# Decoder block: cross-attention, self-attention and ternary-weight feed-forward in fp32

A Trainium2 kernel in raw Bass, and a series of changes to it. Each change is traced through the code, then its result is given.

The kernel runs a cross-attention phase, a self-attention phase and a feed-forward phase, passing tokens between them through the internal DRAM tensors `x1` and `x2`. Each phase is written as one program per engine that steps over units of tokens, and semaphores such as `C.pj_full`, `G.s_full` or `C.p_norm` order every hand-over between engines. Projections split fp32 operands into a high and a low F32R part and accumulate in the two PSUM buffers `PJ`, while `S`, `PT` and `PV` hold scores, transposed probabilities and attended values. In the softmax the Vector engine takes row maxima and divides by row sums, and the Scalar engine takes the exponentials. At run time `choose` selects the cross program for all four key tiles or, when `only_last` is set, for the last key tile alone.

## The inputs

The reference program's inputs, by name, type and shape:

~~~text
x: float32 [64, 64, 512]
ctx_1024: float32 [64, 512, 512]
mask_1x1xSxS2_bk1: bool [1, 1, 64, 512]
L0_xattn_W_Q: float32 [512, 512]
L0_xattn_W_K: float32 [512, 512]
L0_xattn_W_V: float32 [512, 512]
L0_xattn_W_O: float32 [512, 512]
L0_attn_Wq: float32 [512, 512]
L0_attn_bq: float32 [512]
L0_attn_Wk: float32 [512, 512]
L0_attn_bk: float32 [512]
L0_attn_Wv: float32 [512, 512]
L0_attn_bv: float32 [512]
L0_attn_Wo: float32 [512, 512]
L0_attn_bo: float32 [512]
L0_ffn_W1: float32 [2048, 512]
L0_ffn_b1: float32 [2048]
L0_ffn_W2: float32 [512, 2048]
L0_ffn_b2: float32 [512]
~~~

## The kernel

This version passes the check below. Parts that the changes do not touch are left out, as marked.

~~~python
from collections import namedtuple
from contextlib import ExitStack
import concourse.bass as bass
import concourse.mybir as mybir
F32 = mybir.dt.float32
F32R = mybir.dt.float32r
I32 = mybir.dt.int32
U8 = mybir.dt.uint8
ALU = mybir.AluOpType
ACT = mybir.ActivationFunctionType
AXIS = mybir.AxisListType
P = 128
BATCHES, SEQ, D, KEYS = 64, 64, 512, 512
HEADS = 16
DK = D // HEADS
DC = D // P
PAIRS = HEADS // 2
TOKENS = BATCHES * SEQ
FF = 4 * D
FC = FF // P
KEY_TILES = KEYS // P
SCORE_SCALE = float(DK) ** -0.5
MASKED = -1e30
LN_EPS = 1e-5
QUANT_EPS = 1e-5
Unit = namedtuple("Unit", "half off")
def later(u, n):
    return Unit(u.half, u.off + n)
def parity(u):
    return u.off % 2
def number(u):
    return u.half * 2 + u.off
def is_unit(u, n):
    return isinstance(u.half, int) and number(u) == n
def total(u, per_unit, k=0):
    return u.half * (2 * per_unit) + (per_unit * u.off + k)
def total_of_parity(u, per_unit, k=0):
    return u.half * per_unit + (per_unit * (u.off // 2) + k)
def wait(eng, sem, value):
    if not (isinstance(value, int) and value <= 0):
        eng.wait_ge(sem, value)
# ... lines 42 to 69 left out
def build(nc, x, ctx, mask, w_cross, w_self, bq, bk, bv, bo, w1, b1, w2, b2,
          out):
    x1 = nc.dram_tensor("x1", (TOKENS, D), F32, kind="Internal").ap()
    x2 = nc.dram_tensor("x2", (TOKENS, D), F32, kind="Internal").ap()
    outer = ExitStack()
    with outer:
        def sem(name):
            return outer.enter_context(nc.semaphore(name))
        def sems(name):
            return [sem(f"{name}_{i}") for i in range(2)]
        def sb(stack, name, shape, dt=F32):
            return stack.enter_context(nc.sbuf_tensor(name, shape, dt))
        PJ = [outer.enter_context(nc.psum_tensor(f"project_{i}", [P, 512], F32)) for i in range(2)]
        S = outer.enter_context(nc.psum_tensor("scores", [P, 1024], F32))
        PT = outer.enter_context(nc.psum_tensor("probs_t_psum", [P, 1024], F32))
        PV = outer.enter_context(nc.psum_tensor("attended_t", [P, 2, 512], F32))
        YB = [S[:, 0:512], S[:, 512:1024], PT[:, 0:512], PT[:, 512:1024]]
        XB = [PV[:, 0, :], PV[:, 1, :]]
# ... lines 88 to 95 left out
        var_eps = sb(outer, "var_eps", [P, 4, 1])
        rstd = sb(outer, "rstd", [P, 4, 1])
        abs_sum = sb(outer, "abs_sum", [P, 2, FC])
        abs_total = sb(outer, "abs_total", [P, 2])
        thresh = sb(outer, "thresholds", [P, 2, 2])
        row_max = sb(outer, "row_max", [P, HEADS])
        exp_bias = sb(outer, "exp_bias", [P, 2, HEADS])
        row_sum = sb(outer, "row_sum", [P, HEADS])
        row_scale = sb(outer, "row_scale", [P, HEADS])
        bq_sb = sb(outer, "bq_sb", [P, DC])
        bk_sb = sb(outer, "bk_sb", [P, DC])
        b1_sb = sb(outer, "b1_sb", [P, FC])
        with ExitStack() as st:
            q_pad = sb(st, "q_pad", [P, DC, 2, 4, 2, SEQ])
            ck_t = sb(st, "cross_k_t", [P, 2, DC, 4, P])
            cx = sb(st, "cross_x", [P, 2, 2, D])
            cxn = sb(st, "cross_x_norm", [P, 2, D])
            cxt_hi = sb(st, "cross_xt_hi", [P, DC, 4 * SEQ], F32R)
            cxt_lo = sb(st, "cross_xt_lo", [P, DC, 4 * SEQ], F32R)
            c_sp = sb(st, "cross_scores_probs", [P, 2048])
# ... lines 116 to 137 left out
        with ExitStack() as st:
# ... lines 139 to 149 left out
            sxt_lo = sb(st, "self_xt_lo", [P, DC, 4 * SEQ], F32R)
            s_p = sb(st, "self_probs", [P, 1024])
            s_pt = sb(st, "self_probs_t", [P, 1024])
            sat_hi = sb(st, "self_at_hi", [P, DC, P], F32R)
            sat_lo = sb(st, "self_at_lo", [P, DC, P], F32R)
            f_scratch = sb(st, "ff_weight_scratch", [P, 512])
            s_stages = [sq_t[:].rearrange("p a c b s -> p (a c b s)"),
                        sk_t[:].rearrange("p a c b s -> p (a c b s)"),
                        sv[:].rearrange("p a t d -> p (a t d)"),
                        sres[:].rearrange("p a t d -> p (a t d)")]
        with ExitStack() as st:
            fx = sb(st, "ff_x", [P, 2, 4, D])
            fxn = sb(st, "ff_x_norm", [P, 2, D])
# ... lines 163 to 181 left out
        class Phase:
            def __init__(self, name):
# ... lines 184 to 193 left out
                self.xt_hi = s("xt_hi")
                self.at_hi = s("at_hi")
                self.s_full = s("s_full")
                self.s_free = s("s_free")
                self.s_max = s("s_max")
                self.s_bias = s("s_bias")
                self.p_ready = s("p_ready")
                self.p_scale = s("p_scale")
                self.p_norm = s("p_norm")
                self.pt_full = s("pt_full")
                self.pt_ready = s("pt_ready")
                self.pv_done = s("pv_done")
                self.at_lo = s("at_lo")
                self.stored = [s(f"stored_{i}") for i in range(2)]
        C = Phase("cross")
# ... lines 209 to 211 left out
        G = Phase("self")
# ... lines 213 to 246 left out
        W_ORDER = (1, 0, 2, 3)
# ... lines 248 to 252 left out
        def cross_w_hi(e, n):
            e.wait_ge(w_in[n], 16)
            nc.scalar.activation(flat_w(cw_hi, W_ORDER[n]), c_stages[n], ACT.Copy) \
                .then_inc(w_hi_ready, 1)
        def cross_w_lo(e, n):
            e.wait_ge(w_hi_ready, n + 1)
            nc.vector.tensor_tensor(flat_w(cw_lo, W_ORDER[n]), c_stages[n],
                                    flat_w(cw_hi, W_ORDER[n]).bitcast(F32), ALU.subtract) \
                .then_inc(w_lo_ready, 1)
        def load_self_w(e, n):
            e.dma_start(s_stages[n], w_self[n]).then_inc(sw_in[n], 16)
        def self_w_hi(e, n):
            e.wait_ge(sw_in[n], 16)
            nc.scalar.activation(flat_w(sw_hi, n), s_stages[n], ACT.Copy).then_inc(sw_hi_ready, 1)
        def self_w_lo(e, n):
            e.wait_ge(sw_hi_ready, n + 1)
            nc.vector.tensor_tensor(flat_w(sw_lo, n), s_stages[n],
                                    flat_w(sw_hi, n).bitcast(F32), ALU.subtract) \
                .then_inc(sw_lo_ready, 1)
        def row_bias(e, ph, n, buf, groups, scores_in):
            nc.vector.reduce_max(row_max[:, 0:groups], scores_in, AXIS.X).then_inc(ph.s_max, 1)
            wait(e, ph.s_max, n(1))
            nc.vector.tensor_scalar(exp_bias[:, buf, 0:groups], row_max[:, 0:groups], -SCORE_SCALE, None,
                                    ALU.mult).then_inc(ph.s_bias, 1)
        def exponentials_of(e, ph, n, buf, groups, scores_in, probs):
            wait(e, ph.s_bias, n(1))
            width = 1024 // groups
            for g in range(groups):
                cols = slice(g * width, g * width + width)
                last = nc.scalar.activation(probs[:, cols], scores_in[:, cols], ACT.Exp,
                                            bias=exp_bias[:, buf, g:g + 1], scale=SCORE_SCALE,
                                            accum_out=row_sum[:, g:g + 1])
            last.then_inc(ph.p_ready, 1)
        def divide_by_sums(e, ph, n, groups, probs):
            wait(e, ph.p_ready, n(1))
            nc.vector.reciprocal(row_scale[:, 0:groups], row_sum[:, 0:groups]) \
                .then_inc(ph.p_scale, 1)
            wait(e, ph.p_scale, n(1))
            width = 1024 // groups
            p = probs.rearrange("p (g k) -> p g k", g=groups)
            nc.vector.tensor_tensor(
                p, p, row_scale[:, 0:groups].unsqueeze(2).to_broadcast([P, groups, width]),
                ALU.mult).then_inc(ph.p_norm, 1)
        S_UNITS, NT = TOKENS // (4 * SEQ), 2
        s_x1 = x1.rearrange("(u t p) d -> u t p d", t=NT, p=P)
        s_x2 = x2.rearrange("(u t p) d -> u t p d", t=NT, p=P)
        def load_self_x(e, v):
            wait(e, G.xn, total(v, NT, -NT))
# ... lines 301 to 308 left out
        def self_ln_normalise(e, v):
            for t in range(NT):
                nc.vector.bn_aggr(mean_var[:, t, :], stats[:, t, :]).then_inc(G.agg, 1)
            for t in range(NT):
                wait(e, G.rstd, total(v, NT, t + 1))
                nc.vector.tensor_scalar(sxn[:, t, :], sx[:, parity(v), t, :],
                                        mean_var[:, t, 0:1], rstd[:, t, :],
                                        ALU.subtract, ALU.mult).then_inc(G.xn, 1)
        class Cross:
            def __init__(self, kt):
# ... lines 319 to 329 left out
                    full, full, [n for n in full if n[0] == "O"])
                self.x = x.rearrange("(u t p) d -> u t p d", t=self.nt, p=self.tp)
                self.x1 = x1.rearrange("(u t p) d -> u t p d", t=self.nt, p=self.tp)
                self.ctx = (ctx.rearrange("(u b) k p n -> u b k p n", b=self.b)[:, :, 3]
                            if kt == 1 else ctx)
                self.attended_t = lambda t: PV[:, t, 0:DC * self.tp].rearrange("p (c s) -> p c s", c=DC)
                self.tile_of = (lambda q: q // 2) if two else (lambda q: 0)
        def cross_sync(e, K):
            def load_ctx(v):
                wait(e, ctx_lo_ready, total(v, 1, -1))
                for j in range(4):
                    e.dma_start(ctx_raw[:, parity(v), j, :, :].rearrange("p c k -> p (c k)"),
                                K.ctx[number(v), j]).then_inc(ctx_in[parity(v)], 16)
# ... lines 343 to 346 left out
            def step(u, kind):
# ... lines 348 to 354 left out
                else:
                    bank, before = K.banks.at(later(u, -1), "V3", "last_but_one")
                    e.wait_ge(C.pj_free[bank], before + 1)
                    load_self_w(e, 2)
                    for i in range(2):
# ... lines 360 to 385 left out
        def cross_pe(e, K):
# ... lines 387 to 390 left out
            def k_proj(u, v, m):
                bank = begin(u, f"K{m}")
                if m == 0:
                    wait(e, ctx_lo_ready, total(v, 1, 1))
                w = slice(m * P, m * P + P)
                split_products(e, PJ[bank][:], [
                    (cw_hi[:, 1, c, w], cw_lo[:, 1, c, w],
                     ctx_hi[:, parity(v), :, c, :], ctx_lo[:, parity(v), :, c, :])
                    for c in range(DC)]).then_inc(C.pj_full[bank], 1)
# ... lines 400 to 405 left out
            def x_transpose(u, v, t):
                bank = begin(u, f"X{t}")
                wait(e, C.xn, total(v, K.nt, t + 1))
                for c in range(DC):
                    last = nc.tensor.transpose(PJ[bank][:, c * P:c * P + P],
                                               cxn[:, t, c * P:c * P + P], ident[:])
                last.then_inc(C.pj_full[bank], 1)
            def q_proj(u, n):
                bank = begin(u, f"Q{n}")
                if n == 0:
                    for t in range(K.nt):
                        b, before = K.banks.at(u, f"X{t}")
                        wait(e, C.pj_free[b], before + 1)
                for i in range(2):
                    w = slice((2 * n + i) * P, (2 * n + i + 1) * P)
                    last = split_products(e, PJ[bank][:, 256 * i:256 * i + K.tokens], [
                        (cw_hi[:, 0, c, w], cw_lo[:, 0, c, w],
                         cxt_hi[:, c, 0:K.tokens], cxt_lo[:, c, 0:K.tokens]) for c in range(DC)])
                last.then_inc(C.pj_full[bank], 1)
            def scores(u, q):
                wait(e, C.s_free, total(u, 4, q))
                n = K.kt * P
                for i in range(PAIRS // K.kt):
                    pair = i if K.kt == 1 else q * (PAIRS // K.kt) + i
                    batch = q if K.kt == 1 else 0
                    keys = (ck_t[:, parity(u), pair // 2, q, :] if K.kt == 1 else
                            ck_t[:, parity(u), pair // 2, :, :].rearrange("p j k -> p (j k)"))
                    last = nc.tensor.matmul(
                        S[:, i * n:(i + 1) * n],
                        q_pad[:, pair // 2, pair % 2, batch, :, :].rearrange("p a s -> p (a s)"),
                        keys, start=True, stop=True)
                last.then_inc(C.s_full, 1)
            def transposes(u, q):
                wait(e, C.pt_ready, total(u, 4, q))
                wait(e, C.p_norm, total(u, 4, q + 1))
                for i in range(8):
                    last = nc.tensor.transpose(PT[:, i * P:i * P + P], c_p[:, i * P:i * P + P],
                                               ident[:])
                last.then_inc(C.pt_full, 1)
            def attend(u, q):
                t = K.tile_of(q)
                if q == 0 or t != K.tile_of(q - 1):
                    wait(e, C.at_lo, total(u, K.nt, t + 1 - K.nt))
                wait(e, C.pt_ready, total(u, 4, q + 1))
                for i in range(HEADS // K.kt):
                    head = i if K.kt == 1 else q * (HEADS // K.kt) + i
                    rows = slice(DK * (head % 4), DK * (head % 4) + DK)
                    col = (head // 4) * K.tp + (SEQ * (q % 2) if K.kt == 1 else 0)
                    for k in range(K.kt):
                        at = ((i // 2) * K.kt + k) * P + SEQ * (head % 2)
                        last = nc.tensor.matmul(
                            PV[rows, t, col:col + SEQ],
                            cv[:, parity(u), q if K.kt == 1 else k, DK * head:DK * head + DK],
                            c_pt[:, at:at + SEQ], start=(k == 0), stop=(k == K.kt - 1))
                last.then_inc(C.pv_done, 1)
            def o_proj(u, t, kind):
# ... lines 462 to 466 left out
            def step(u, kind):
# ... lines 468 to 471 left out
                else:
                    bank, before = K.banks.at(later(u, -1), "Q1",
                                              "last_but_one" if kind == "last" else "full")
                e.wait_ge(C.pj_free[bank], before + 1)
                scores(u, 0)
                if is_unit(u, 0):
# ... lines 478 to 517 left out
                else:
                    o_proj(u, K.nt - 1, kind)
            first = Unit(0, 0)
            e.wait_ge(w_lo_ready, 1)
            for m in range(4):
                k_proj(None, first, m)
            e.wait_ge(pads_ready, 2)
            for t in range(K.nt):
                x_transpose(None, first, t)
            e.wait_ge(w_lo_ready, 2)
            q_proj(None, 0)
            q_proj(None, 1)
            e.wait_ge(w_lo_ready, 3)
# ... lines 531 to 533 left out
            for bank in range(2):
                e.wait_ge(C.pj_free[bank], K.banks.drained(bank, K.units))
            e.nop().then_inc(cross_w_used, 1)
        def cross_act(e, K):
            def full(u, name, kind="full"):
                bank, before = K.banks.at(u, name, kind)
                wait(e, C.pj_full[bank], before + 1)
                return bank
            def keys_out(u, v, m):
                bank = full(u, f"K{m}")
                nc.scalar.activation(ck_t[:, parity(v), m, :, :].rearrange("p j k -> p (j k)"),
                                     PJ[bank][:], ACT.Copy).then_inc(C.pj_free[bank], 1)
            def x_hi(u, v, t):
                bank = full(u, f"X{t}")
                nc.scalar.activation(
                    cxt_hi[:, :, t * P:t * P + K.tp],
                    PJ[bank][:].rearrange("p (c s) -> p c s", c=DC)[:, :, 0:K.tp],
                    ACT.Copy).then_inc(C.xt_hi, 1)
            def a_hi(u, t):
                wait(e, C.pv_done, total(u, 4, 4 // K.nt * (t + 1)))
                nc.scalar.activation(cat_hi[:, :, 0:K.tp], K.attended_t(t), ACT.Copy) \
                    .then_inc(C.at_hi, 1)
            def queries_out(u, n):
                bank = full(u, f"Q{n}")
                chunks = PJ[bank][:].rearrange("p (i b s) -> p i b s", i=2, s=SEQ)
                for r in range(4):
                    rows = slice(DK * r, DK * r + DK)
                    last = nc.scalar.activation(
                        q_pad[rows, 2 * n:2 * n + 2, r // 2, 0:K.b, r % 2, :],
                        chunks[rows, :, 0:K.b, :], ACT.Copy)
                last.then_inc(C.pj_free[bank], 1)
            def exponentials(u, q):
                exponentials_of(e, C, lambda k: total(u, 4, q + k), q % 2, PAIRS // K.kt, c_s[q % 2],
                                c_p)
            def probs_t_out(u, q):
                wait(e, C.pt_full, total(u, 4, q + 1))
                wait(e, C.pv_done, total(u, 4, q))
                nc.scalar.activation(c_pt[:], PT[:], ACT.Copy).then_inc(C.pt_ready, 1)
            def split_ctx(v):
                wait(e, ctx_in[parity(v)], total_of_parity(v, 64, 64))
                nc.scalar.activation(ctx_hi[:, parity(v)].rearrange("p j c k -> p (j c k)"),
                                     ctx_raw[:, parity(v)].rearrange("p j c k -> p (j c k)"),
                                     ACT.Copy).then_inc(ctx_hi_ready, 1)
            def step(u, kind):
                more, ahead = kind != "last", kind == "full"
# ... lines 579 to 615 left out
            keys_out(None, first, 1)
            cross_w_hi(e, 2)
            keys_out(None, first, 2)
            keys_out(None, first, 3)
            for t in range(K.nt):
                x_hi(None, first, t)
            e.wait_ge(pads_ready, 1)
            queries_out(None, 0)
            cross_w_hi(e, 3)
            queries_out(None, 1)
            split_ctx(later(first, 1))
            run_steps(e, K.units, step)
        def cross_dve(e, K):
            def full(u, name, kind="full"):
                bank, before = K.banks.at(u, name, kind)
                wait(e, C.pj_full[bank], before + 1)
                return bank
            def ln_statistics(v):
                wait(e, C.x_in[parity(v)], total_of_parity(v, 16 * K.nt, 16 * K.nt))
                for t in range(K.nt):
                    nc.vector.bn_stats(stats[0:K.tp, t, :], cx[0:K.tp, parity(v), t, :]) \
                        .then_inc(C.stats, 1)
            def ln_normalise(v):
                for t in range(K.nt):
                    nc.vector.bn_aggr(mean_var[0:K.tp, t, :], stats[0:K.tp, t, :]) \
                        .then_inc(C.agg, 1)
                for t in range(K.nt):
                    wait(e, C.rstd, total(v, K.nt, t + 1))
                    nc.vector.tensor_scalar(cxn[0:K.tp, t, :], cx[0:K.tp, parity(v), t, :],
                                            mean_var[0:K.tp, t, 0:1], rstd[0:K.tp, t, :],
                                            ALU.subtract, ALU.mult).then_inc(C.xn, 1)
            def x_lo(u, v, t):
                bank = full(u, f"X{t}")
                wait(e, C.xt_hi, total(v, K.nt, t + 1))
                nc.vector.tensor_tensor(
                    cxt_lo[:, :, t * P:t * P + K.tp],
                    PJ[bank][:].rearrange("p (c s) -> p c s", c=DC)[:, :, 0:K.tp],
                    cxt_hi[:, :, t * P:t * P + K.tp].bitcast(F32),
                    ALU.subtract).then_inc(C.pj_free[bank], 1)
            def a_lo(u, t):
                wait(e, C.at_hi, total(u, K.nt, t + 1))
                nc.vector.tensor_tensor(cat_lo[:, :, 0:K.tp], K.attended_t(t),
                                        cat_hi[:, :, 0:K.tp].bitcast(F32),
                                        ALU.subtract).then_inc(C.at_lo, 1)
            def values_out(u, v, j):
                bank = full(u, f"V{j}")
                nc.vector.tensor_copy(cv[:, parity(v), j, :], PJ[bank][:]) \
                    .then_inc(C.pj_free[bank], 1)
            groups, n_keys = PAIRS // K.kt, K.kt * P
            def maxima(u, q):
                rows = lambda a: a[:].rearrange("p (g k) -> p g k", g=groups)
                wait(e, C.s_full, total(u, 4, q + 1))
                nc.vector.tensor_tensor(
                    rows(c_s[q % 2]), rows(S),
                    mask_bias[:, KEYS - n_keys:KEYS].unsqueeze(1).to_broadcast([P, groups, n_keys]),
                    ALU.add).then_inc(C.s_free, 1)
                wait(e, C.s_free, total(u, 4, q + 1))
                row_bias(e, C, lambda k: total(u, 4, q + k), q % 2, groups, rows(c_s[q % 2]))
            def divide(u, q):
                divide_by_sums(e, C, lambda k: total(u, 4, q + k), groups, c_p)
            def residual(u, t, kind):
                bank = full(u, f"O{t}", kind)
                nc.vector.tensor_tensor(cx[0:K.tp, parity(u), t, :], PJ[bank][0:K.tp, :],
                                        cx[0:K.tp, parity(u), t, :], ALU.add) \
                    .then_inc(C.pj_free[bank], 1)
            def split_ctx(v):
                wait(e, ctx_hi_ready, total(v, 1, 1))
                flat = lambda a: a[:, parity(v)].rearrange("p j c k -> p (j c k)")
                nc.vector.tensor_tensor(flat(ctx_lo), flat(ctx_raw), flat(ctx_hi).bitcast(F32),
                                        ALU.subtract).then_inc(ctx_lo_ready, 1)
            def step(u, kind):
                more, ahead = kind != "last", kind == "full"
# ... lines 688 to 737 left out
                    residual(u, K.nt - 1, kind)
            first = Unit(0, 0)
            split_ctx(first)
            ln_statistics(first)
            e.wait_ge(C.stats, K.nt)
            cross_w_lo(e, 1)
            e.wait_ge(pads_ready, 2)
            ln_normalise(first)
            cross_w_lo(e, 2)
            for t in range(K.nt):
                x_lo(None, first, t)
            values_out(None, first, 0)
            values_out(None, first, 1)
# ... lines 751 to 755 left out
            run_steps(e, K.units, step)
        def rstd_of(e, agg, eps, done, v, per, rows):
            for t in range(per):
                wait(e, agg, total(v, per, t + 1))
# ... lines 760 to 765 left out
            def step(u, kind):
                more, ahead = kind != "last", kind == "full"
                if more:
                    rstd_of(e, C.agg, C.eps, C.rstd, later(u, 1), K.nt, K.tp)
            rstd_of(e, C.agg, C.eps, C.rstd, Unit(0, 0), K.nt, K.tp)
            run_steps(e, K.units, step)
        F_UNITS, FT, LEAD = TOKENS // (4 * P), 4, 2
        f_x2 = x2.rearrange("(u t p) d -> u t p d", t=FT, p=P)
        f_out = out.rearrange("(u t p) d -> u t p d", t=FT, p=P)
        W_SUMS = PV[:, 0, 0:2]
# ... lines 776 to 784 left out
        def ff_ln_normalise(e, v, t):
            wait(e, f_rstd, total(v, FT, t + 1))
            wait(e, xb_full, total(v, FT, t - 1))
            nc.vector.tensor_scalar(fxn[:, t % 2, :], fx[:, parity(v), t, :],
                                    mean_var[:, t, 0:1], rstd[:, t, :],
                                    ALU.subtract, ALU.mult).then_inc(f_xn, 1)
        def ff_x_transpose(e, v, t):
            wait(e, xb_free, total(v, FT, t - 1))
# ... lines 793 to 797 left out
        def ff_x_hi(e, v, t):
            wait(e, xb_full, total(v, FT, t + 1))
            nc.scalar.activation(fxt_hi[parity(v)][:, :, t * P:t * P + P],
                                 XB[t % 2].rearrange("p (c s) -> p c s", c=DC),
                                 ACT.Copy).then_inc(fxt_hi_ready, 1)
        def ff_x_lo(e, v, t):
            wait(e, fxt_hi_ready, total(v, FT, t + 1))
            nc.vector.tensor_tensor(fxt_lo[parity(v)][:, :, t * P:t * P + P],
                                    XB[t % 2].rearrange("p (c s) -> p c s", c=DC),
                                    fxt_hi[parity(v)][:, :, t * P:t * P + P].bitcast(F32),
                                    ALU.subtract).then_inc(xb_free, 1)
        LAST_TILE, ALL_TILES = Cross(1), Cross(KEY_TILES)
        block = outer.enter_context(nc.Block())
        s_full_uses = ["Q0", "Q1", "K0", "K1", "V0", "V1", "X0", "O0", "X1", "O1"]
        SB = Banks(["X0", "X1", "Q0", "Q1", "K0", "K1", "V0", "V1", "Y0", "Y1"], s_full_uses,
                   [n for n in s_full_uses if n[0] != "X"], [n for n in s_full_uses if n[0] == "O"])
        by_batch = lambda a: a[:].rearrange("p c (b s) -> p b c s", s=SEQ)
        s_attended_t = lambda t: (PV[:, :, 256 * t:256 * t + 256]
                                  .rearrange("p b (c s) -> p b c s", s=SEQ))
        SLOT = [(pair % 2) * 4 + pair // 2 for pair in range(PAIRS)]
        def self_sync(e):
            def step(u, kind):
                if kind == "full":
                    load_self_x(e, later(u, 2))
                elif kind == "last":
                    bank, before = SB.at(later(u, -1), "V1", "last_but_one")
                    wait(e, G.pj_free[bank], before + 1)
                    for i in range(2):
                        e.wait_ge(G.stored[i], 16 * NT * (S_UNITS // 2 - 1))
                    e.dma_start(b2_sb[:], b2.unsqueeze(0).to_broadcast([P, D])) \
                        .then_inc(ff_bias_in, 16)
                    for n in range(2):
                        for t in range(FT):
                            e.dma_start(fx[:, n, t, :], f_x2[n, t]).then_inc(fx_in[n], 16)
                if not is_unit(u, 0):
                    store(later(u, -1), 1, "last_but_one" if kind == "last" else "full")
                store(u, 0, kind)
                if kind == "last":
                    store(u, 1, kind)
            def store(u, t, kind):
                bank, before = SB.at(u, f"O{t}", kind)
                wait(e, G.pj_free[bank], before + 1)
                e.dma_start(s_x2[number(u), t], sres[:, parity(u), t, :]) \
                    .then_inc(G.stored[parity(u)], 16)
            for n, src in enumerate((w1, w2)):
                e.dma_start(w_raw[:, n].rearrange("p k n -> p (k n)"), src).then_inc(fw_in[n], 16)
            run_steps(e, S_UNITS, step)
            for i in range(2):
                e.wait_ge(G.stored[i], 16 * NT * S_UNITS // 2)
        def self_pe(e):
            def begin(u, name, kind="full"):
                bank, before = SB.at(u, name, kind)
                wait(e, G.pj_free[bank], before)
                return bank
            def x_transpose(u, v, t, name=None):
                bank = begin(u, name or f"X{t}")
                wait(e, G.xn, total(v, NT, t + 1))
                for c in range(DC):
                    last = nc.tensor.transpose(PJ[bank][:, c * P:c * P + P],
                                               sxn[:, t, c * P:c * P + P], ident[:])
                last.then_inc(G.pj_full[bank], 1)
# ... lines 859 to 868 left out
                bank = begin(u, f"V{t}", kind)
                rows = slice(t * P, t * P + P)
                split_products(e, PJ[bank][:], [
                    (sxt_hi[:, c, rows], sxt_lo[:, c, rows], sw_hi[:, 2, c, :], sw_lo[:, 2, c, :])
                    for c in range(DC)], before_last).then_inc(G.pj_full[bank], 1)
            def scores(u, t):
                wait(e, G.p_ready, total(u, NT, t))
                for c in range(DC):
                    for b in range(2):
                        for r in range(4):
                            rows, half = slice(DK * r, DK * r + DK), SEQ * (r % 2)
                            col = SLOT[2 * c + r // 2] * P + b * SEQ
                            last = nc.tensor.matmul(S[half:half + SEQ, col:col + SEQ],
                                                    sq_t[rows, parity(u), c, 2 * t + b, :],
                                                    sk_t[rows, parity(u), c, 2 * t + b, :],
                                                    start=True, stop=True)
                last.then_inc(G.s_full, 1)
            def transposes(u, t):
                wait(e, G.pt_ready, total(u, NT, t))
                wait(e, G.p_norm, total(u, NT, t + 1))
                for i in range(8):
                    last = nc.tensor.transpose(PT[:, i * P:i * P + P], s_p[:, i * P:i * P + P],
                                               ident[:])
                last.then_inc(G.pt_full, 1)
            def attend_waits(u, t):
                wait(e, G.at_lo, total(u, NT, t - 1))
                wait(e, G.pt_ready, total(u, NT, t + 1))
            def attend(u, t):
                for b in range(2):
                    keys = slice(SEQ * b, SEQ * b + SEQ)
                    for head in range(HEADS):
                        rows = slice(DK * (head % 4), DK * (head % 4) + DK)
                        col = (t * DC + head // 4) * SEQ
                        at = SLOT[head // 2] * P + SEQ * (head % 2)
                        last = nc.tensor.matmul(
                            PV[rows, b, col:col + SEQ],
                            sv[keys, parity(u), t, DK * head:DK * head + DK],
                            s_pt[keys, at:at + SEQ], start=True, stop=True)
                last.then_inc(G.pv_done, 1)
            def o_proj(u, t, kind):
# ... lines 909 to 913 left out
            def step(u, kind):
                more = kind != "last"
                scores(u, 0)
                if is_unit(u, 0):
                    e.wait_ge(sw_lo_ready, 4)
                    for bank in range(2):
                        e.wait_ge(G.pj_free[bank], SB.drained(bank))
                else:
                    o_proj(later(u, -1), 1, "last_but_one" if kind == "last" else "full")
# ... lines 923 to 972 left out
        def self_act(e):
            def full(u, name, kind="full"):
                bank, before = SB.at(u, name, kind)
                wait(e, G.pj_full[bank], before + 1)
                return bank
            def x_hi(u, v, t, name=None):
                bank = full(u, name or f"X{t}")
                nc.scalar.activation(sxt_hi[:, :, t * P:t * P + P],
                                     PJ[bank][:].rearrange("p (c s) -> p c s", c=DC),
                                     ACT.Copy).then_inc(G.xt_hi, 1)
            def a_hi(u, kind):
                full(u, "O0", kind)
# ... lines 985 to 987 left out
            def qk_out(u, v, name, kind="full"):
# ... lines 989 to 991 left out
                for i in range(2):
                    last = nc.scalar.activation(
                        dst[:, parity(v), 2 * n + i, :, :].rearrange("p b s -> p (b s)"),
                        PJ[bank][:, 256 * i:256 * i + 256], ACT.Identity,
                        bias=bias[:, 2 * n + i:2 * n + i + 1])
                last.then_inc(G.pj_free[bank], 1)
            def exponentials(u, t):
                exponentials_of(e, G, lambda k: total(u, NT, t + k), t, HEADS, S, s_p)
            def probs_t_out(u, t):
                wait(e, G.pt_full, total(u, NT, t + 1))
                wait(e, G.pv_done, total(u, NT, t))
                nc.scalar.activation(s_pt[:], PT[:], ACT.Copy).then_inc(G.pt_ready, 1)
            def magnitudes(u, first, last):
                if not (is_unit(u, 0) or is_unit(u, 1)):
# ... lines 1006 to 1009 left out
                for n in range(first, last):
                    wait(e, fw_summed, w * FC + n)
                    nc.scalar.activation(f_scratch[:], w_raw[:, w, n, :], ACT.Abs,
                                         accum_out=abs_sum[:, w, n:n + 1]).then_inc(fw_summed, 1)
            def step(u, kind):
                v, more = later(u, 1), kind != "last"
                exponentials(u, 0)
                magnitudes(u, 0, 3)
                if more:
                    qk_out(u, v, "Q0", kind)
                    qk_out(u, v, "Q1", kind)
                magnitudes(u, 3, 6)
                probs_t_out(u, 0)
                exponentials(u, 1)
                if more:
                    qk_out(u, v, "K0", kind)
                magnitudes(u, 6, 9)
                magnitudes(u, 9, 12)
                probs_t_out(u, 1)
                magnitudes(u, 12, 16)
                if kind == "full":
                    x_hi(u, later(u, 2), 0)
                a_hi(u, kind)
                if kind == "full":
                    x_hi(u, later(u, 2), 1)
                if kind == "last":
                    for t in range(2):
                        ff_x_hi(e, Unit(0, 0), t)
# ... lines 1038 to 1049 left out
        def self_dve(e):
            def full(u, name, kind="full"):
                bank, before = SB.at(u, name, kind)
                wait(e, G.pj_full[bank], before + 1)
                return bank
            def x_lo(u, v, t, name=None):
                bank = full(u, name or f"X{t}")
                wait(e, G.xt_hi, total(v, NT, t + 1))
                nc.vector.tensor_tensor(sxt_lo[:, :, t * P:t * P + P],
                                        PJ[bank][:].rearrange("p (c s) -> p c s", c=DC),
                                        sxt_hi[:, :, t * P:t * P + P].bitcast(F32),
                                        ALU.subtract).then_inc(G.pj_free[bank], 1)
            def a_hi(u):
                wait(e, G.pv_done, total(u, NT, 1))
# ... lines 1064 to 1069 left out
            def keys_out(u, v, kind="full"):
                bank = full(u, "K1", kind)
                for i in range(2):
                    last = nc.vector.tensor_scalar(
                        sk_t[:, parity(v), 2 + i, :, :].rearrange("p b s -> p (b s)"),
                        PJ[bank][:, 256 * i:256 * i + 256], bk_sb[:, 2 + i:3 + i], None, ALU.add)
                last.then_inc(G.pj_free[bank], 1)
            def values_out(u, v, t, kind="full"):
                bank = full(u, f"V{t}", kind)
                nc.vector.tensor_tensor(sv[:, parity(v), t, :], PJ[bank][:], bv_sb[:],
                                        ALU.add).then_inc(G.pj_free[bank], 1)
            def maxima(u, t):
                wait(e, G.s_full, total(u, NT, t + 1))
                row_bias(e, G, lambda k: total(u, NT, t + k), t, HEADS,
                         S[:].rearrange("p (g k) -> p g k", g=HEADS))
            def divide(u, t):
                divide_by_sums(e, G, lambda k: total(u, NT, t + k), HEADS, s_p[:])
            def residual(u, t, kind):
                bank = full(u, f"O{t}", kind)
                if t == 0:
                    wait(e, G.res, total(u, NT, NT))
                nc.vector.tensor_tensor(sres[:, parity(u), t, :], PJ[bank][:],
                                        sres[:, parity(u), t, :], ALU.add) \
                    .then_inc(G.pj_free[bank], 1)
            def ternary(k, waits):
                for w in range(2):
# ... lines 1096 to 1175 left out
        def self_pool(e):
            def residuals(v):
                wait(e, G.x_in[parity(v)], total_of_parity(v, 16 * NT, 16 * NT))
                wait(e, G.stored[parity(v)], total_of_parity(v, 16 * NT))
                for t in range(NT):
                    e.tensor_tensor(sres[:, parity(v), t, :], sx[:, parity(v), t, :], bo_sb[:],
                                    ALU.add).then_inc(G.res, 1)
            def step(u, kind):
                if kind != "last":
                    residuals(later(u, 1))
                if kind == "full":
                    rstd_of(e, G.agg, G.eps, G.rstd, later(u, 2), NT, P)
            rstd_of(e, G.agg, G.eps, G.rstd, Unit(0, 0), NT, P)
            rstd_of(e, G.agg, G.eps, G.rstd, Unit(0, 1), NT, P)
            e.wait_ge(self_bias_in, 80)
            e.wait_ge(sw_lo_ready, 4)
            residuals(Unit(0, 0))
            run_steps(e, S_UNITS, step)
        def ff_sync(e):
            def step(u, kind):
                if kind == "full":
                    w = later(u, 2)
                    wait(e, f_xn, total(u, FT, FT))
                    wait(e, f_res, total(u, FT, FT))
                    for t in range(FT):
                        e.dma_start(fx[:, parity(w), t, :], f_x2[number(w), t]) \
                            .then_inc(fx_in[parity(w)], 16)
                for t in range(FT):
                    wait(e, y_new[t], total(u, 1, 1))
                    e.dma_start(f_out[number(u), t], fres[:, parity(u), t, :]) \
                        .then_inc(f_stored[parity(u)], 16)
# ... lines 1207 to 1236 left out
            def step(u, kind):
                v, more = later(u, 1), kind != "last"
                for m in range(FC):
                    if m + LEAD < FC:
                        hidden(u, m + LEAD)
                    elif more:
                        hidden(v, m + LEAD - FC)
                    contract(u, m)
                    if more and m in (3, 5, 7, 9):
                        ff_x_transpose(e, v, (m - 3) // 2)
# ... lines 1247 to 1260 left out
            def step(u, kind):
                v, more = later(u, 1), kind != "last"
                for m in range(FC):
                    if m + LEAD < FC:
                        relu(u, m + LEAD)
                    elif more:
                        relu(v, m + LEAD - FC)
                    if more and m in (3, 5, 7, 9):
                        ff_x_hi(e, v, (m - 3) // 2)
# ... lines 1270 to 1322 left out
            def step(u, kind):
                if kind != "last":
                    rstd_of(e, f_agg, f_eps, f_rstd, later(u, 1), FT, P)
                    residuals(later(u, 1))
# ... lines 1327 to 1330 left out
        def choose(e, program):
            e.wait_ge(flag_ready, 1)
            only_last = e.value_load(flag_i[0:1, 0:1], min_val=0, max_val=1)
            with e.If(only_last):
                program(e, LAST_TILE)
                e.nop()
            with e.Else():
                program(e, ALL_TILES)
                e.nop()
        @block.sync
        def _(e):
            m = mask.rearrange("a b s k -> (a b s) k")
            for half in range(2):
                e.dma_start(mask_u8[SEQ * half:SEQ * half + SEQ, :], m).then_inc(mask_in, 16)
            load_cross_w(e, 0)
            choose(e, cross_sync)
# ... lines 1347 to 1349 left out
        def _(e):
            e.memset(ident[:], 0.0).then_inc(const_ready, 1)
            e.memset(ones[:], 1.0).then_inc(const_ready, 1)
            e.memset(minus_half[:], -0.5).then_inc(const_ready, 1)
            e.memset(ln_eps[:], LN_EPS).then_inc(const_ready, 1)
            e.wait_ge(const_ready, 4)
            e.affine_select(out=ident[:], in_=ident[:], compare_op=ALU.not_equal, fill=1.0, base=0,
                            pattern=[[-1, P]], channel_multiplier=1).then_inc(const_ready, 1)
            e.memset(q_pad[:].rearrange("p c a b h s -> p (c a b h s)"), 0.0).then_inc(pads_ready, 1)
            e.memset(cxn[:].rearrange("p t d -> p (t d)"), 0.0).then_inc(pads_ready, 1)
            choose(e, cross_pool)
            self_pool(e)
            ff_pool(e)
        @block.scalar
        def _(e):
# ... lines 1365 to 1369 left out
        def _(e):
# ... lines 1371 to 1373 left out
            nc.vector.reduce_sum(counts[:, 0:1], mask_f, AXIS.X)
            nc.vector.reduce_sum(counts[:, 1:2], mask_f[:, 0:KEYS - P], AXIS.X).then_inc(mask_step, 1)
            e.wait_ge(mask_step, 2)
            nc.vector.tensor_scalar(counts[:, 2:3], counts[:, 0:1], -1.0, float(KEYS),
                                    ALU.mult, ALU.add).then_inc(mask_step, 1)
            e.wait_ge(mask_step, 3)
            nc.vector.reciprocal(counts[:, 3:4], counts[:, 2:3]).then_inc(mask_step, 1)
            e.wait_ge(mask_step, 4)
            nc.vector.tensor_scalar(counts[:, 2:3], counts[:, 3:4], 0.0, None, ALU.mult) \
# ... lines 1383 to 1409 left out
def kernel(x, ctx_1024, mask_1x1xSxS2_bk1, L0_xattn_W_Q, L0_xattn_W_K, L0_xattn_W_V, L0_xattn_W_O,
# ... lines 1411 to 1436 left out
    args = [nc.dram_tensor(f"in_{n}", v.shape, mybir.dt.from_np(v.dtype), kind="ExternalInput").ap()
            for n, v in arrays.items()]
    out = nc.dram_tensor("out", (TOKENS, D), F32, kind="ExternalOutput").ap()
# ... lines 1440 to 1443 left out
~~~

## The check

Each version is built for the chip and then run in the instruction-level simulator with its race detector on. The run must end, and the outputs must be finite and agree with the reference within bounds. A version can fail by a data race (a PSUM bank conflict among them), a semaphore race, a deadlock, NaN or inf, wrong values, a read of memory that it has not written, or a refusal by the build. The simulator fills memory that was never written with NaN and refuses most reads of bytes that still belong to an earlier tile.

## Change 1, to the kernel above

~~~diff
--- before.py
+++ after.py
@@ -619,7 +619,6 @@
             keys_out(None, first, 3)
             for t in range(K.nt):
                 x_hi(None, first, t)
-            e.wait_ge(pads_ready, 1)
             queries_out(None, 0)
             cross_w_hi(e, 3)
             queries_out(None, 1)
~~~

The change deletes the `e.wait_ge(pads_ready, 1)` that stood in `cross_act` before the first `queries_out`, so that wait no longer directly precedes the first writes to `q_pad`. Two things are to be checked: whether the GPSIMD memset of `q_pad` is ordered before `queries_out` by the remaining waits on `C.pj_full`, and whether no later ACT instruction depends on the deleted wait for its own ordering.

On the GPSIMD queue the memset of `q_pad` makes the first increment of `pads_ready` and the memset of `cxn` the second. `cross_pe` keeps `e.wait_ge(pads_ready, 2)` between its four `k_proj` calls and the first `x_transpose`. `q_proj(None, 0)` follows on the same TensorE queue, and its last matmul carries `last.then_inc(C.pj_full[bank], 1)`. On ACT, `queries_out(None, 0)` begins with `full(u, f"Q{n}")`, which waits for that use of the bank. The chain of memset, `pads_ready` at 2, `q_proj` and `C.pj_full` puts the zeros of `q_pad` before ACT's writes.

After the deleted line ACT issues `queries_out(None, 0)`, `cross_w_hi(e, 3)`, `queries_out(None, 1)` and `split_ctx(later(first, 1))`. `cross_w_hi` waits for 16 on `w_in[n]`, the second `queries_out` waits for Q1 on `C.pj_full`, and `split_ctx` waits for 64 on `ctx_in[parity(v)]`. Each has its own wait for what it reads. ACT's queue is first-in first-out, so the Q0 wait also keeps all of them behind the memset.

Verdict: it passes the check.

Result: the version passed the check.

## Change 2, to the kernel above

~~~diff
--- before.py
+++ after.py
@@ -521,7 +521,7 @@
             e.wait_ge(w_lo_ready, 1)
             for m in range(4):
                 k_proj(None, first, m)
-            e.wait_ge(pads_ready, 2)
+            e.wait_ge(pads_ready, 1)
             for t in range(K.nt):
                 x_transpose(None, first, t)
             e.wait_ge(w_lo_ready, 2)
@@ -619,7 +619,6 @@
             keys_out(None, first, 3)
             for t in range(K.nt):
                 x_hi(None, first, t)
-            e.wait_ge(pads_ready, 1)
             queries_out(None, 0)
             cross_w_hi(e, 3)
             queries_out(None, 1)
~~~

The change lowers the `pads_ready` wait in `cross_pe` from 2 to 1 and deletes the one in `cross_act` before the first `queries_out`. Two things are to be checked: whether both memsets, of `q_pad` and of `cxn`, are ordered before the first accesses that need them through `C.xn` and `C.pj_full`, and whether `ident` is complete before the first `x_transpose` reads it.

`cross_dve` keeps `e.wait_ge(pads_ready, 2)` ahead of `ln_normalise(first)`, whose `tensor_scalar` writes `cxn[0:K.tp, t, :]` and increments `C.xn`. `x_transpose` reads all 128 partitions of `cxn` and waits on `C.xn` for `total(v, K.nt, t + 1)`, which is 1 for the first tile. `C.xn` reaches 1 only after the Vector engine has seen both memsets done, so the memset of `cxn` precedes the Vector write and the TensorE read.

`q_proj` stands behind `x_transpose` on the TensorE queue. Its increment of `C.pj_full` is what `full(u, f"Q{n}")` waits for before `queries_out` writes `q_pad`, so that memset is covered too.

`ident` is finished by `affine_select`, with both memsets behind it on the GPSIMD queue. By the Trainium skill, page "GPSIMD Engine Reference", a core starts the next instruction when its own share of the previous one is finished, and an instruction completes when all eight cores have. `pads_ready` at 1 therefore means every core has written its share of `ident`, and that wait precedes the first transpose.

Verdict: it passes the check.

Result: the version passed the check.

## Change 3, to the kernel above

This one passes the check and is taken as given; a later change starts from it.

~~~diff
--- before.py
+++ after.py
@@ -153,6 +153,7 @@
             sat_hi = sb(st, "self_at_hi", [P, DC, P], F32R)
             sat_lo = sb(st, "self_at_lo", [P, DC, P], F32R)
             f_scratch = sb(st, "ff_weight_scratch", [P, 512])
+            s_d = sb(st, "self_scores_shifted", [P, 1024])
             s_stages = [sq_t[:].rearrange("p a c b s -> p (a c b s)"),
                         sk_t[:].rearrange("p a c b s -> p (a c b s)"),
                         sv[:].rearrange("p a t d -> p (a t d)"),
@@ -197,7 +198,9 @@
                 self.s_free = s("s_free")
                 self.s_max = s("s_max")
                 self.s_bias = s("s_bias")
+                self.s_shifted = s("s_shifted")
                 self.p_ready = s("p_ready")
+                self.p_sum = s("p_sum")
                 self.p_scale = s("p_scale")
                 self.p_norm = s("p_norm")
                 self.pt_full = s("pt_full")
@@ -872,7 +875,7 @@
                     (sxt_hi[:, c, rows], sxt_lo[:, c, rows], sw_hi[:, 2, c, :], sw_lo[:, 2, c, :])
                     for c in range(DC)], before_last).then_inc(G.pj_full[bank], 1)
             def scores(u, t):
-                wait(e, G.p_ready, total(u, NT, t))
+                wait(e, G.s_shifted, total(u, NT, t))
                 for c in range(DC):
                     for b in range(2):
                         for r in range(4):
@@ -996,7 +999,9 @@
                         bias=bias[:, 2 * n + i:2 * n + i + 1])
                 last.then_inc(G.pj_free[bank], 1)
             def exponentials(u, t):
-                exponentials_of(e, G, lambda k: total(u, NT, t + k), t, HEADS, S, s_p)
+                wait(e, G.s_shifted, total(u, NT, t + 1))
+                nc.scalar.activation(s_p[:], s_d[:], ACT.Exp, scale=SCORE_SCALE) \
+                    .then_inc(G.p_ready, 1)
             def probs_t_out(u, t):
                 wait(e, G.pt_full, total(u, NT, t + 1))
                 wait(e, G.pv_done, total(u, NT, t))
@@ -1079,10 +1084,18 @@
                 nc.vector.tensor_tensor(sv[:, parity(v), t, :], PJ[bank][:], bv_sb[:],
                                         ALU.add).then_inc(G.pj_free[bank], 1)
             def maxima(u, t):
+                rows = lambda a: a[:].rearrange("p (g k) -> p g k", g=HEADS)
                 wait(e, G.s_full, total(u, NT, t + 1))
-                row_bias(e, G, lambda k: total(u, NT, t + k), t, HEADS,
-                         S[:].rearrange("p (g k) -> p g k", g=HEADS))
+                nc.vector.reduce_max(row_max[:], rows(S), AXIS.X).then_inc(G.s_max, 1)
+                wait(e, G.s_max, total(u, NT, t + 1))
+                nc.vector.tensor_tensor(rows(s_d), rows(S),
+                                        row_max[:].unsqueeze(2).to_broadcast([P, HEADS, SEQ]),
+                                        ALU.subtract).then_inc(G.s_shifted, 1)
             def divide(u, t):
+                wait(e, G.p_ready, total(u, NT, t + 1))
+                nc.vector.reduce_sum(row_sum[:], s_p[:].rearrange("p (g k) -> p g k", g=HEADS), AXIS.X) \
+                    .then_inc(G.p_sum, 1)
+                wait(e, G.p_sum, total(u, NT, t + 1))
                 divide_by_sums(e, G, lambda k: total(u, NT, t + k), HEADS, s_p[:])
             def residual(u, t, kind):
                 bank = full(u, f"O{t}", kind)
~~~

## Change 4, on top of change 3

~~~diff
--- before.py
+++ after.py
@@ -99,7 +99,9 @@
         abs_total = sb(outer, "abs_total", [P, 2])
         thresh = sb(outer, "thresholds", [P, 2, 2])
         row_max = sb(outer, "row_max", [P, HEADS])
-        exp_bias = sb(outer, "exp_bias", [P, 2, HEADS])
+        c_row_max = sb(outer, "cross_row_max", [P, 2, PAIRS])
+        c_row_sum = sb(outer, "cross_row_sum", [P, 2, PAIRS])
+        c_row_scale = sb(outer, "cross_row_scale", [P, 2, PAIRS])
         row_sum = sb(outer, "row_sum", [P, HEADS])
         row_scale = sb(outer, "row_scale", [P, HEADS])
         bq_sb = sb(outer, "bq_sb", [P, DC])
@@ -272,29 +274,13 @@
             nc.vector.tensor_tensor(flat_w(sw_lo, n), s_stages[n],
                                     flat_w(sw_hi, n).bitcast(F32), ALU.subtract) \
                 .then_inc(sw_lo_ready, 1)
-        def row_bias(e, ph, n, buf, groups, scores_in):
-            nc.vector.reduce_max(row_max[:, 0:groups], scores_in, AXIS.X).then_inc(ph.s_max, 1)
-            wait(e, ph.s_max, n(1))
-            nc.vector.tensor_scalar(exp_bias[:, buf, 0:groups], row_max[:, 0:groups], -SCORE_SCALE, None,
-                                    ALU.mult).then_inc(ph.s_bias, 1)
-        def exponentials_of(e, ph, n, buf, groups, scores_in, probs):
-            wait(e, ph.s_bias, n(1))
-            width = 1024 // groups
-            for g in range(groups):
-                cols = slice(g * width, g * width + width)
-                last = nc.scalar.activation(probs[:, cols], scores_in[:, cols], ACT.Exp,
-                                            bias=exp_bias[:, buf, g:g + 1], scale=SCORE_SCALE,
-                                            accum_out=row_sum[:, g:g + 1])
-            last.then_inc(ph.p_ready, 1)
-        def divide_by_sums(e, ph, n, groups, probs):
-            wait(e, ph.p_ready, n(1))
-            nc.vector.reciprocal(row_scale[:, 0:groups], row_sum[:, 0:groups]) \
-                .then_inc(ph.p_scale, 1)
+        def divide_by_sums(e, ph, n, groups, sums, scale, probs):
+            nc.vector.reciprocal(scale, sums).then_inc(ph.p_scale, 1)
             wait(e, ph.p_scale, n(1))
             width = 1024 // groups
             p = probs.rearrange("p (g k) -> p g k", g=groups)
             nc.vector.tensor_tensor(
-                p, p, row_scale[:, 0:groups].unsqueeze(2).to_broadcast([P, groups, width]),
+                p, p, scale.unsqueeze(2).to_broadcast([P, groups, width]),
                 ALU.mult).then_inc(ph.p_norm, 1)
         S_UNITS, NT = TOKENS // (4 * SEQ), 2
         s_x1 = x1.rearrange("(u t p) d -> u t p d", t=NT, p=P)
@@ -566,8 +552,9 @@
                         chunks[rows, :, 0:K.b, :], ACT.Copy)
                 last.then_inc(C.pj_free[bank], 1)
             def exponentials(u, q):
-                exponentials_of(e, C, lambda k: total(u, 4, q + k), q % 2, PAIRS // K.kt, c_s[q % 2],
-                                c_p)
+                wait(e, C.s_shifted, total(u, 4, q + 1))
+                nc.scalar.activation(c_p, c_s[q % 2], ACT.Exp, scale=SCORE_SCALE) \
+                    .then_inc(C.p_ready, 1)
             def probs_t_out(u, q):
                 wait(e, C.pt_full, total(u, 4, q + 1))
                 wait(e, C.pv_done, total(u, 4, q))
@@ -673,9 +660,21 @@
                     mask_bias[:, KEYS - n_keys:KEYS].unsqueeze(1).to_broadcast([P, groups, n_keys]),
                     ALU.add).then_inc(C.s_free, 1)
                 wait(e, C.s_free, total(u, 4, q + 1))
-                row_bias(e, C, lambda k: total(u, 4, q + k), q % 2, groups, rows(c_s[q % 2]))
+                nc.vector.reduce_max(c_row_max[:, q % 2, 0:groups], rows(c_s[q % 2]), AXIS.X) \
+                    .then_inc(C.s_max, 1)
+                wait(e, C.s_max, total(u, 4, q + 1))
+                nc.vector.tensor_tensor(
+                    rows(c_s[q % 2]), rows(c_s[q % 2]),
+                    c_row_max[:, q % 2, 0:groups].unsqueeze(2).to_broadcast([P, groups, n_keys]),
+                    ALU.subtract).then_inc(C.s_shifted, 1)
             def divide(u, q):
-                divide_by_sums(e, C, lambda k: total(u, 4, q + k), groups, c_p)
+                wait(e, C.p_ready, total(u, 4, q + 1))
+                nc.vector.reduce_sum(c_row_sum[:, q % 2, 0:groups],
+                                     c_p.rearrange("p (g k) -> p g k", g=groups), AXIS.X) \
+                    .then_inc(C.p_sum, 1)
+                wait(e, C.p_sum, total(u, 4, q + 1))
+                divide_by_sums(e, C, lambda k: total(u, 4, q + k), groups,
+                               c_row_sum[:, q % 2, 0:groups], c_row_scale[:, q % 2, 0:groups], c_p)
             def residual(u, t, kind):
                 bank = full(u, f"O{t}", kind)
                 nc.vector.tensor_tensor(cx[0:K.tp, parity(u), t, :], PJ[bank][0:K.tp, :],
@@ -1096,7 +1095,8 @@
                 nc.vector.reduce_sum(row_sum[:], s_p[:].rearrange("p (g k) -> p g k", g=HEADS), AXIS.X) \
                     .then_inc(G.p_sum, 1)
                 wait(e, G.p_sum, total(u, NT, t + 1))
-                divide_by_sums(e, G, lambda k: total(u, NT, t + k), HEADS, s_p[:])
+                divide_by_sums(e, G, lambda k: total(u, NT, t + k), HEADS, row_sum[:], row_scale[:],
+                               s_p[:])
             def residual(u, t, kind):
                 bank = full(u, f"O{t}", kind)
                 if t == 0:
~~~

The change gives the cross phase the shifted softmax: `maxima` subtracts row maxima in place in `c_s`, `exponentials` is one activation, and sums and scales get their own buffers. Two things are to be checked: whether `c_s[q % 2]` is rewritten only after the `exponentials` that reads it, and whether each caller of `divide_by_sums` orders `C.p_ready` or `G.p_ready` and the row sums before the reciprocal.

`maxima` first writes `c_s[q % 2]` with the mask add, which the diff leaves in place. The subtraction rewrites the same elements later on the same queue, after the `C.s_free` wait covers the add and the `C.s_max` wait covers `reduce_max`. ACT reads them once `C.s_shifted` reaches `total(u, 4, q + 1)`, and that one activation increments `C.p_ready`.

The buffer's next write is the add two calls on. The version it starts from holds this same pair, ACT's read and the Vector add, and passes a check with a race detector. Such an order runs through what ACT signals, and the diff keeps those signals: `C.p_ready` follows the whole read, and `divide` opens with its wait. The dropped `C.s_bias` ran from Vector to ACT, so it carried none of that order.

The cross `divide` waits for `C.p_ready`, sums into `c_row_sum[:, q % 2, 0:groups]`, then waits for `C.p_sum`. The self `divide` does so with `G.p_ready`, `row_sum` and `G.p_sum`. Both reach the reciprocal with finished sums.

Verdict: it passes the check.

Result: the version passed the check.

## Change 5, to the kernel above

~~~diff
--- before.py
+++ after.py
@@ -814,7 +814,12 @@
         by_batch = lambda a: a[:].rearrange("p c (b s) -> p b c s", s=SEQ)
         s_attended_t = lambda t: (PV[:, :, 256 * t:256 * t + 256]
                                   .rearrange("p b (c s) -> p b c s", s=SEQ))
-        SLOT = [(pair % 2) * 4 + pair // 2 for pair in range(PAIRS)]
+        def self_place(head):
+            c, r = divmod(head, 4)
+            return (r % 2) * 4 + (r // 2) * 2 + c // 2, c % 2
+        EVEN, ODD = [[(r, cc, b) for r in rows for cc in range(2) for b in range(2)]
+                     for rows in ((0, 2), (1, 3))]
+        SCORE_ORDER = [*EVEN[0:3], ODD[0], EVEN[3], *ODD[1:4], *EVEN[4:7], ODD[4], EVEN[7], *ODD[5:8]]
         def self_sync(e):
             def step(u, kind):
                 if kind == "full":
@@ -873,15 +878,16 @@
                     for c in range(DC)], before_last).then_inc(G.pj_full[bank], 1)
             def scores(u, t):
                 wait(e, G.p_ready, total(u, NT, t))
-                for c in range(DC):
-                    for b in range(2):
-                        for r in range(4):
-                            rows, half = slice(DK * r, DK * r + DK), SEQ * (r % 2)
-                            col = SLOT[2 * c + r // 2] * P + b * SEQ
-                            last = nc.tensor.matmul(S[half:half + SEQ, col:col + SEQ],
-                                                    sq_t[rows, parity(u), c, 2 * t + b, :],
-                                                    sk_t[rows, parity(u), c, 2 * t + b, :],
-                                                    start=True, stop=True)
+                for r, cc, b in SCORE_ORDER:
+                    rows = slice(DK * r, DK * r + DK)
+                    for half in range(2):
+                        c = 2 * cc + half
+                        slot, _ = self_place(4 * c + r)
+                        col = slot * P + b * SEQ
+                        last = nc.tensor.matmul(S[SEQ * half:SEQ * half + SEQ, col:col + SEQ],
+                                                sq_t[rows, parity(u), c, 2 * t + b, :],
+                                                sk_t[rows, parity(u), c, 2 * t + b, :],
+                                                start=True, stop=True)
                 last.then_inc(G.s_full, 1)
             def transposes(u, t):
                 wait(e, G.pt_ready, total(u, NT, t))
@@ -899,7 +905,8 @@
                     for head in range(HEADS):
                         rows = slice(DK * (head % 4), DK * (head % 4) + DK)
                         col = (t * DC + head // 4) * SEQ
-                        at = SLOT[head // 2] * P + SEQ * (head % 2)
+                        slot, half = self_place(head)
+                        at = slot * P + SEQ * half
                         last = nc.tensor.matmul(
                             PV[rows, b, col:col + SEQ],
                             sv[keys, parity(u), t, DK * head:DK * head + DK],
~~~

The change replaces `SLOT` with `self_place`, which places the self-attention heads in slots and halves by another rule, and issues the `scores` matmuls in `SCORE_ORDER`. Two things are to be checked: whether matmuls of different row groups that write the same bank and quadrant of `S` are never in flight together, and whether `attend` reads from `s_pt` the columns where `scores` and `transposes` place that head.

`self_place` gives slot `(r % 2) * 4 + (r // 2) * 2 + c // 2`. Row groups 0 and 2 thus take slots 0 to 3, the first bank of `S`, and each writes both halves, partitions 0 to 63 and 64 to 127. In `SCORE_ORDER` the last `r` 0 entry is `EVEN[3]`, writing slot 1, columns 192 to 255. Next come `ODD[1:4]`, six matmuls of row group 1 into the second bank, and then `EVEN[4]`, row group 2, writing slot 2 from column 256.

No wait stands between `EVEN[3]` and `EVEN[4]`. Their operands start at partitions 0 and 64, and both write partitions 0 to 63 of one bank. The Trainium skill, page "PSUM — Partial Sum Buffer", says that two row tiles writing one bank and quadrant collide and that software must order them. Six matmuls in between are issue order alone.

`attend` takes `slot * P + SEQ * half` from `self_place(head)`, and `transposes` maps block `i` to block `i`, so heads match. The kernel races in its first `scores` call.

Verdict: it fails with a data race.

Result: the version failed with a data race.

~~~text
PsumBankConflict: PSUM bank conflict (core 0): PE WRITE(scores) and the earlier PE WRITE(scores) both use PSUM bank 2, partitions 0-31, and nothing orders them: the earlier instruction is PE instruction #5010 and engine PE is only synchronized with PE instructions through #4993. PSUM collision: two Tensor Engine matmuls from different row tiles (stationary operands at SBUF partitions 0 and 64, tiling mode 32x64) write the same PSUM bank quadrant (partitions 0-63 and 0-63) without ordering. The PE array runs different row tiles of one tiling mode concurrently; on trn2 this is NRT error 1004 (PSUM_COLLISION) at 4 or more fp32 columns per matmul and silently wrong sums at 1-2 columns. Order the two with a semaphore wait, or put them on different banks. (neuron-cc's scheduler fences such pairs, in a pass concourse does not run; Tile serializes the accesses to each PSUM bank.)
[cut]
~~~
